# A change to a kernel

A Trainium2 kernel in Tile. Each change is traced through the code before it is run; then its result is given, and at the end why.

## The inputs

From the reference program:

~~~python
kernel_name = 'mk_hybrid_d1_jaxref_r4_895a68'
~~~

The reference program's inputs, by name, type and shape:

~~~text
L0_attn_a_x: float32 [2, 2048, 256]
L0_attn_a_wq: float32 [256, 256]
L0_attn_a_wk: float32 [256, 256]
L0_attn_a_wv: float32 [256, 256]
L0_attn_a_wo: float32 [256, 256]
L0_attn_b_Wqk: float32 [256, 512]
L0_attn_b_bqk: float32 [512]
L0_attn_b_Wgate: float32 [256, 16]
L0_attn_b_bgate: float32 [16]
L0_attn_b_Wproj: float32 [256, 256]
L0_attn_b_bproj: float32 [256]
L0_ffn_gate_w: float32 [8, 256]
L0_ffn_w1: float32 [8, 256, 256]
L0_ffn_w2: float32 [8, 256, 256]
~~~

## The kernel

This version passes the check below. Parts that the changes do not touch are left out, as marked.

~~~python
from contextlib import ExitStack
import concourse.bass as bass
import concourse.tile as tile
from concourse import mybir
from concourse._compat import with_exitstack
F32 = mybir.dt.float32
I32 = mybir.dt.int32
BF16 = mybir.dt.bfloat16
AF = mybir.ActivationFunctionType
ALU = mybir.AluOpType
AX = mybir.AxisListType
PSUM = bass.MemoryType.PSUM
DRAM = bass.MemoryType.DRAM
P = 128
B, S, D = 2, 2048, 256
N = B * S
NT = N // P
GT = 4
NG = NT // GT
GW = GT * P
BG = NG // B
NC = D // P
H, HD = 16, 16
HW = HD + 1
EPS_LN = 1e-5
EPS_ATTN = 1e-6
E, F = 8, 256
CAP = N // E
THRESHOLD = 0.9
XR = D + E
NROW = N + CAP
PAD = 256
# ... lines 33 to 41 left out
TOK = D4 + D + H
# ... lines 43 to 45 left out
def _constants():
# ... lines 47 to 49 left out
    parts, first, two, sel = {}, {}, {}, {}
# ... lines 51 to 89 left out
    at, all_parts, cols = {}, [], 0
# ... lines 91 to 96 left out
        at[place] = (begin, cols - begin)
    return np.ascontiguousarray(np.concatenate(all_parts, 1)), at
@with_exitstack
def hybrid_kernel(ctx: ExitStack, tc: tile.TileContext, x, wq, wk, wv, wo, wqk, bqk, wgate, bgate, wproj, bproj,
                  gate_wt, w1t, w2t, consts, out, at):
    nc = tc.nc
    cpool = ctx.enter_context(tc.tile_pool(name="const", bufs=1))
    xpool = ctx.enter_context(tc.tile_pool(name="x", bufs=1))
    dpool = ctx.enter_context(tc.tile_pool(name="dram", bufs=1, space=DRAM))
# ... lines 106 to 110 left out
    def part(t, name):
        o, n = at[name]
        return t[:, o : o + n]
    def weight(src, name, cols, queue, pool=cpool):
# ... lines 115 to 117 left out
    cst = constants(cpool, "parts", F32, nc.scalar)
    two = cpool.tile([P, at["two"][1]], BF16, name="cst_two")
    def con(name):
        return part(cst, name)
    ident = con("ident")
    ident_bf, mask_sb = part(two, "ident_bf"), part(two, "window")
    xt = x.rearrange("b s d -> (b s) d").rearrange("(g n p) d -> g p n d", p=P, n=GT)
    xg = []
# ... lines 126 to 130 left out
    zeros = cpool.tile([P, XR], F32, name="zeros")
# ... lines 132 to 149 left out
        for to, n in ((0, C4), (C4, P - C4)):
# ... lines 151 to 159 left out
    class Norm:
        def __init__(self, pool, xin, n=GT, tag=""):
            self.pool, self.xin, self.n, self.tag = pool, xin, n, tag
            self.stats = pool.tile([P, n, 6], F32, name="ln_stats", tag=f"ln_stats{tag}")
            self.mv = pool.tile([P, n, 2], F32, name="ln_mv", tag=f"ln_mv{tag}")
            self.rstd = pool.tile([P, n], F32, name="ln_rstd", tag=f"ln_rstd{tag}")
        def measure(self, i):
            nc.vector.bn_stats(self.stats[:, i, :], self.xin[:, i, :])
            nc.vector.bn_aggr(self.mv[:, i, :], self.stats[:, i, :])
        def scale(self):
            nc.vector.tensor_scalar_add(self.rstd, self.mv[:, :, 1], EPS_LN)
            nc.gpsimd.tensor_tensor(self.rstd, self.rstd, con("neg_half")[:, 0 : self.n], ALU.pow)
        def apply(self, xn, i):
            nc.vector.tensor_scalar(xn[:, i, 0:D], self.xin[:, i, :], self.mv[:, i, 0:1], self.rstd[:, i : i + 1],
                                    ALU.subtract, ALU.mult)
        def apply_scalar(self, xn, tiles):
            if tiles:
                shift = self.pool.tile([P, self.n], F32, name="ln_shift", tag=f"ln_shift{self.tag}")
                nc.vector.scalar_tensor_tensor(shift, self.mv[:, :, 0], -1.0, self.rstd, ALU.mult, ALU.mult)
            for i in tiles:
                nc.scalar.activation(xn[:, i, 0:D], self.xin[:, i, :], AF.Identity, bias=shift[:, i : i + 1],
                                     scale=self.rstd[:, i : i + 1])
    def transposed(pool, psum, xn, copies=None, n=GT):
        xnT = pool.tile([P, NC, GW], F32, name="xnT", tag="xnT")[:, :, 0 : n * P]
        for c in range(NC):
            pt = psum.tile([P, GW], F32, name="xnT_ps", tag="mm")[:, 0 : n * P]
# ... lines 186 to 192 left out
    def warm(psum, data, n):
        ps = psum.tile([P, D], F32, name="warm_ps", tag="mm")
        for _ in range(n):
            nc.tensor.matmul(ps, data[:, 0:P], data[:, 0:D], start=True, stop=True)
# ... lines 197 to 199 left out
    def measure(of, g, *tiles):
        if g in of:
            for i in tiles:
                of[g].norm.measure(i)
    def linear_attention(route):
        with ExitStack() as st:
            one = st.enter_context(tc.tile_pool(name="la_one", bufs=1))
            wk_sb, wq_sb = (weight(w, f"{n}_sb", D, nc.scalar, one) for w, n in ((wk, "wk"), (wq, "wq")))
            fst = constants(one, "first", F32, nc.scalar)
# ... lines 209 to 211 left out
            mm = st.enter_context(tc.tile_pool(name="la_mm", bufs=3, space=PSUM))
            sc = st.enter_context(tc.tile_pool(name="la_sc", bufs=1, space=PSUM))
            pkv = st.enter_context(tc.tile_pool(name="la_kv", bufs=1, space=PSUM))
            nil = zeros[:, 0:1].to_broadcast([P, GW])
            vms = []
            for n in range(3):
                vm = one.tile([P, 544], F32, name=f"vm{n}")
                nc.gpsimd.memset(vm, 0.0)
                vms.append(vm)
            groups, routes = {}, {}
            class Group:
                def __init__(self, g):
                    self.g, self.begun = g, {}
                    self.norm = Norm(pool, xg[g])
                def normalize(self, on_scalar=()):
                    self.xn = pool.tile([P, GT, XR], F32, name="la_xn", tag="xn", bufs=1)
                    for i in range(GT):
                        if i not in on_scalar:
                            self.norm.apply(self.xn, i)
                    self.norm.apply_scalar(self.xn, on_scalar)
                def transposes(self, copies="ACT"):
                    self.xnT = transposed(pool, mm, self.xn, copies)
                def project(self, w, hf):
                    ps = mm.tile([P, GW], F32, name="qk_ps", tag="mm")
                    for c in range(NC):
                        nc.tensor.matmul(ps, w[:, c, hf * P : (hf + 1) * P], self.xnT[:, c, :],
                                         start=(c == 0), stop=(c == NC - 1))
                    r = pool.tile([P, GW], F32, name="f_relu", tag="f_relu")
                    e = pool.tile([P, GW], F32, name="f_exp", tag="f_exp")
                    nc.scalar.activation(r, ps, AF.Relu)
                    nc.scalar.activation(e, ps, AF.Exp)
                    return r, e
                def feature(self, dst, of):
                    r, e = self.begun.pop(of)
                    nc.vector.scalar_tensor_tensor(dst, e, 1.0, r, ALU.min, ALU.add)
                def keys(self, hf):
                    if hf == 0:
                        self.kT = pool.tile([P, 2, GW], F32, name="kT", tag="kT")
                        self.z = pool.tile([P, 2, GW], F32, name="z", tag="z", bufs=1)
                        self.zl = pool.tile([P, 2], F32, name="z_last", tag="z_last")
                    self.begun["k"] = self.project(wk_sb, hf)
                def key_sums(self, hf):
                    self.feature(self.kT[:, hf, :], "k")
                    init = 0.0 if self.g % BG == 0 else groups[self.g - 1].zl[:, hf : hf + 1]
                    nc.vector.tensor_tensor_scan(self.z[:, hf, :], self.kT[:, hf, :], nil, init, ALU.add, ALU.add)
                    nc.gpsimd.tensor_copy(self.zl[:, hf : hf + 1], self.z[:, hf, GW - 1 : GW])
                def queries(self, hf):
                    if hf == 0:
                        self.qT = pool.tile([P, 2, GW], F32, name="qT", tag="qT", bufs=1)
                    self.begun["q"] = self.project(wq_sb, hf)
                def products(self, hf, engine=nc.gpsimd):
                    self.feature(self.qT[:, hf, :], "q")
                    engine.tensor_tensor(self.z[:, hf, :], self.qT[:, hf, :], self.z[:, hf, :], ALU.mult)
                def normalizers(self):
                    d_ps = mm.tile([P, P], F32, name="den_ps", tag="mm")
                    hr = part(fst, "head_rows").rearrange("p (h r) -> p h r", h=2)
                    for hf in range(2):
                        for i in range(GT):
                            nc.tensor.matmul(d_ps[32 * i : 32 * i + 32, :], hr[:, hf, :],
                                             self.z[:, hf, i * P : (i + 1) * P], start=(hf == 0), stop=(hf == 1))
                    self.den = pool.tile([P, P], F32, name="den", tag="den")
                    nc.vector.tensor_scalar_add(self.den, d_ps, EPS_ATTN)
                    nc.vector.reciprocal(self.den, self.den)
                def divide(self):
                    rh = part(fst, "row_heads").rearrange("p (i h c) -> p i h c", i=GT, h=2)
                    self.qd = qd = pool.tile([P, 2, GW], F32, name="qd", tag="qd")
                    r_ps = [mm.tile([P, GW], F32, name="rden_ps", tag="mm") for _ in range(2)]
                    for hf in range(2):
                        for i in range(GT):
                            nc.tensor.matmul(r_ps[hf][:, i * P : (i + 1) * P], rh[:, i, hf, :], self.den, start=True,
                                             stop=True)
                    for hf in range(2):
                        nc.vector.tensor_tensor(qd[:, hf, :], r_ps[hf], self.qT[:, hf, :], ALU.mult)
                def masked_queries(self, both=False):
                    self.qm = qm = pool.tile([P, 2, 2, GW], F32, name="qm", tag="qm")
                    for par in range(2):
                        o = at["parity"][0] + par
                        if par and both:
# ... lines 290 to 295 stand in the diff
            def finished(g, i):
                if g < NG - 1:
                    if i == 0:
                        routes[g] = route(g, mm)
                    routes[g].norm.measure(i)
                    done = routes[g] if i == GT - 1 else None
                else:
                    if i == 0:
                        end["xr"] = pool.tile([P, GT, XR], F32, name="xr_end", tag="xn", bufs=1)
                    if i % 2 == 0:
                        tails.append(route(g, mm, i, 2, end["xr"]))
                    tails[-1].norm.measure(i % 2)
                    done = tails[-1] if i % 2 else None
                if done:
                    done.store()
                    done.norm.scale()
            class Tile:
                def __init__(self, g, i):
                    self.g, self.i = g, i
                    self.tok = slice(i * P, (i + 1) * P)
                def scores(self):
                    own, tok = groups[self.g], self.tok
                    self.s_ps = s_ps = [sc.tile([P, 4, P], F32, name=f"s_ps{j}", tag=f"sc{j}") for j in range(4)]
                    for hf in range(2):
                        for j in range(4):
                            rows = slice(32 * j, 32 * j + 32)
                            nc.tensor.matmul(s_ps[j][:, 2 * hf : 2 * hf + 2, :], own.kT[rows, hf, tok],
                                             own.qm[rows, :, hf, tok], start=True, stop=True)
                def masks(self):
                    s_ps = self.s_ps
                    causal = part(fst, "causal").unsqueeze(1).to_broadcast([P, 4, P])
                    self.at_sb = []
                    for j in range(4):
                        a = pool.tile([P, 4, P], F32, name="a_sb", tag=f"a{j}")
                        if j == 3:
                            raw = pool.tile([P, 4, P], F32, name="a_raw", tag="a_raw")
                            nc.scalar.copy(raw, s_ps[j])
                            nc.gpsimd.tensor_tensor(a, raw, causal, ALU.mult)
                        else:
                            nc.vector.tensor_tensor(a, s_ps[j], causal, ALU.mult)
                        self.at_sb.append(a)
                def values(self):
                    own, tok = groups[self.g], self.tok
                    v_ps = mm.tile([P, D], F32, name="v_ps", tag="mm")
                    for c in range(NC):
                        nc.tensor.matmul(v_ps, own.xnT[:, c, tok], wv_sb[:, c, :], start=(c == 0), stop=(c == NC - 1))
                    self.vm = vm = vms[(self.g * GT + self.i) % 3]
                    for par in range(2):
# ... lines 344 to 349 stand in the diff
                    self.kt = pool.tile([P, NC, P], F32, name="k_tok", tag="k_tok")
                    nc.scalar.copy(self.kt, k_ps)
                def outputs(self):
                    g, i, vm = self.g, self.i, self.vm
                    qd = groups[g].qd
                    first = g % BG == 0 and i == 0
                    last = g % BG == BG - 1 and i == GT - 1
                    oT_ps = mm.tile([P, 2, P], F32, name="oT_ps", tag="mm")
                    if not first:
                        for hf in range(2):
                            nc.tensor.matmul(oT_ps[:, hf, :], carried["state"][:, hf, :], qd[:, hf, self.tok],
                                             start=(hf == 0), stop=False, skip_group_check=True)
                    for hf in range(2):
                        for par in range(2):
                            for j in range(4):
                                o = par * D + (4 * hf + j) * 32
                                nc.tensor.matmul(oT_ps[32 * j : 32 * j + 32, hf, :], vm[:, o : o + 32],
                                                 self.at_sb[j][:, 2 * hf + par, :],
                                                 start=(first and hf == 0 and par == 0), stop=(hf == 1 and par == 1),
                                                 skip_group_check=True)
                    self.oT = pool.tile([P, NC, P], F32, name="oT", tag="oT")
                    nc.scalar.copy(self.oT, oT_ps)
                    if not last:
                        if first:
                            carried["sums"] = pkv.tile([P, 2, P], F32, name="st_ps", tag="kv")
                        st_ps = carried["sums"]
                        pairs = vm.rearrange("p (a b) -> p a b", a=2)[:, :, 0:D].rearrange(
                            "p a (q s e) -> p q a s e", s=2, e=HD)[:, :, :, 0, :]
                        for hf in range(2):
                            nc.tensor.matmul(st_ps[:, hf, :].rearrange("p (q a e) -> p q a e", a=2, e=HD),
                                             self.kt[:, hf, :], pairs[:, 4 * hf : 4 * hf + 4, :, :],
                                             start=(first and hf == 0), stop=True, skip_group_check=True)
                        carried["state"] = state = spool.tile([P, 2, P], F32, name="state", tag="state")
                        nc.vector.tensor_tensor(state, st_ps,
                                                part(fst, "heads").unsqueeze(1).to_broadcast([P, 2, P]), ALU.mult)
                def project(self):
                    y_ps = mm.tile([P, D], F32, name="wo_ps", tag="mm")
                    for c in range(NC):
                        nc.tensor.matmul(y_ps, self.oT[:, c, :], wo_sb[:, c, :], start=(c == 0), stop=(c == NC - 1))
                    x = xg[self.g][:, self.i, :]
# ... lines 390 to 396 stand in the diff
                elif i == 2:
# ... lines 398 to 404 stand in the diff
                    call(groups, coming, "masked_queries")
                if i == 0:
                    call(routes, past - 1, "probabilities")
                    if coming + 1 < NG:
                        groups[behind] = Group(behind)
                    measure(groups, behind, 0, 1)
                elif i == 1:
# ... lines 412 to 422 stand in the diff
                    call(groups, coming, "keys", 0)
                elif i == 1:
                    call(routes, past, "normalize", range(GT))
                    call(groups, coming, "queries", 0)
# ... lines 427 to 445 stand in the diff
                    call(groups, coming, "keys", 1)
                elif i == 1:
                    call(groups, coming, "products", 0)
                    call(groups, coming, "queries", 1)
                    measure(groups, behind, 2)
                elif i == 2:
                    measure(groups, behind, 3)
                    if behind in groups:
                        groups[behind].norm.scale()
# ... lines 455 to 499 stand in the diff
                tails[1].pairs(nc.vector)
                tails[1].ranks()
    landed = mybir.DependencyInfo(mybir.DependencyClass.Sync, mybir.DependencyReason.DATA)
    order = mybir.DependencyInfo(mybir.DependencyClass.NoSync, mybir.DependencyReason.SCHED_ONLY)
    def router(st, acc, name):
        rows = dpool.tile([NROW, XR], F32, name=f"rows_{name}")
        for k in range(N, NROW, P):
            nc.sync.dma_start(out=rows[k : k + P, :], in_=zeros)
            nc.sync.dma_start(out=acc[k : k + P, :], in_=zeros[:, 0:D])
        acc_t = acc[0:N, :].rearrange("(g n p) d -> g p n d", p=P, n=GT)
        rows_t = rows[0:N, :].rearrange("(g n p) d -> g p n d", p=P, n=GT)
        pool = st.enter_context(tc.tile_pool(name=f"mr_{name}", bufs=1))
        score = pool.tile([P, 2, NT // 2, E], F32, name="score")
        class Route:
            def __init__(self, g, psum, first=0, n=GT, xr=None):
                self.g, self.psum, self.first, self.n, self.xr = g, psum, first, n, xr
                self.tiles = slice(first, first + n)
                self.norm = Norm(pool, xg[g][:, self.tiles, :], n, first or "")
            def store(self):
                nc.sync.dma_start(out=acc_t[self.g, :, self.tiles, :], in_=self.norm.xin)
            def normalize(self, on_scalar=()):
                if self.xr is None:
                    self.xr = pool.tile([P, GT, XR], F32, name="xr", tag="xr")
                self.xr = self.xr[:, self.tiles, :]
                for i in range(self.n):
                    if i not in on_scalar:
                        self.norm.apply(self.xr, i)
                self.norm.apply_scalar(self.xr, on_scalar)
            def transposes(self, copies=None):
                self.xnT = transposed(pool, self.psum, self.xr, copies, self.n)
            def logits(self):
                lt_ps = self.psum.tile([P, P], F32, name="lt_ps", tag="mm")[0 : 32 * self.n]
                for c in range(NC):
                    for i in range(self.n):
                        nc.tensor.matmul(lt_ps[32 * i : 32 * i + 32, :], gate_sb[:, c, :],
                                         self.xnT[:, c, i * P : (i + 1) * P], start=(c == 0), stop=(c == NC - 1))
                self.lt = pool.tile([P, P], F32, name="lt", tag="lt")[0 : 32 * self.n]
                nc.scalar.copy(self.lt, lt_ps)
            def probabilities(self):
                n = self.n
                l_ps = self.psum.tile([P, n, 32], F32, name="l_ps", tag="mm")
                nc.tensor.transpose(l_ps.rearrange("p i r -> p (i r)"), self.lt, ident[0 : 32 * n, 0 : 32 * n])
                l_ps = l_ps[:, :, 0:E]
                mx = pool.tile([P, n], F32, name="r_max", tag=f"r_max{n}")
                nc.vector.reduce_max(mx, l_ps, axis=AX.X)
                ex = pool.tile([P, n, E], F32, name="r_exp", tag=f"r_exp{n}")
                nc.vector.tensor_tensor(ex, l_ps, mx.unsqueeze(2).to_broadcast([P, n, E]), ALU.subtract)
                nc.scalar.activation(ex, ex, AF.Exp)
                self.ex = ex
            def normalized(self):
                ex, n = self.ex, self.n
                sums = pool.tile([P, n], F32, name="r_sum", tag=f"r_sum{n}")
                nc.vector.reduce_sum(sums, ex, axis=AX.X)
                nc.vector.reciprocal(sums, sums)
                self.pr = pool.tile([P, n, E], F32, name="probs", tag=f"probs{self.first or n}")
                nc.vector.tensor_tensor(self.pr, ex, sums.unsqueeze(2).to_broadcast([P, n, E]), ALU.mult)
                nc.gpsimd.tensor_copy(self.xr[:, :, D:XR], self.pr)
                nc.sync.dma_start(out=rows_t[self.g, :, self.tiles, :], in_=self.xr)
            def pairs(self, engine=nc.gpsimd):
                n = self.n
                mine = self.pr.unsqueeze(3).to_broadcast([P, n, E, E])
                theirs = self.pr.unsqueeze(2).to_broadcast([P, n, E, E])
                bef = pool.tile([P, GT, 2, E, E], F32, name="bef", tag="bef")[:, 0:n]
# ... lines 563 to 565 left out
                engine.tensor_tensor(tie.rearrange("p i a b -> p i (a b)"), tie.rearrange("p i a b -> p i (a b)"),
                                     con("earlier").unsqueeze(1).to_broadcast([P, n, E * E]), ALU.mult)
                engine.tensor_tensor(bef[:, :, 0], bef[:, :, 0], tie, ALU.add)
                engine.tensor_tensor(bef[:, :, 1], bef[:, :, 0], theirs, ALU.mult)
                self.bef = bef
            def ranks(self):
                both = pool.tile([P, GT, 2, E], F32, name="both", tag="both")[:, 0 : self.n]
                nc.vector.reduce_sum(both, self.bef, axis=AX.X)
                rank, front = both[:, :, 0, :], both[:, :, 1, :]
                nc.vector.tensor_scalar(front, front, THRESHOLD, -16.0, ALU.is_ge, ALU.mult)
                nc.vector.scalar_tensor_tensor(rank, rank, 1.0, self.pr, ALU.add, ALU.subtract)
                t = (self.g * GT + self.first) // 2
                half = score[:, :, t : t + self.n // 2, :].rearrange("p h t e -> p t h e")
                nc.vector.tensor_tensor(half, front.rearrange("p (t h) e -> p t h e", h=2),
                                        rank.rearrange("p (t h) e -> p t h e", h=2), ALU.subtract)
        return Route, rows, score
    def experts(acc, name, rows, score):
        with ExitStack() as st:
            pool = st.enter_context(tc.tile_pool(name=f"mx_{name}", bufs=2))
            one = st.enter_context(tc.tile_pool(name=f"mo_{name}", bufs=1))
            mm = st.enter_context(tc.tile_pool(name=f"mm_{name}", bufs=4, space=PSUM))
            yp = st.enter_context(tc.tile_pool(name=f"my_{name}", bufs=2, space=PSUM))
            sm = st.enter_context(tc.tile_pool(name=f"ms_{name}", bufs=2, space=PSUM))
# ... lines 589 to 592 left out
            r_ps = sm.tile([P, 2, P], F32, name="r_ps", tag="sm")
# ... lines 594 to 648 left out
            runs, masks = [], []
# ... lines 650 to 706 left out
                row = pool.tile([P, GT], F32, name="row", tag="row")
# ... lines 708 to 737 left out
            for e in range(E):
# ... lines 739 to 751 left out
                for b in range(GT):
# ... lines 753 to 758 left out
                    add = nc.gpsimd.indirect_dma_start(
# ... lines 760 to 763 left out
                    for other in added:
                        tc.add_manual_dep(add.ins, other.ins.name, landed, reason="sums of the expert before")
# ... lines 766 to 770 left out
    def windowed_attention(src, added, route):
        src_t = src[0:N, :].rearrange("(g n p) d -> g p n d", p=P, n=GT)
        with ExitStack() as st:
            one = st.enter_context(tc.tile_pool(name="wa_one", bufs=1))
            pool = st.enter_context(tc.tile_pool(name="wa", bufs=2))
            kpool = st.enter_context(tc.tile_pool(name="wa_k", bufs=2))
            mm = st.enter_context(tc.tile_pool(name="wa_mm", bufs=4, space=PSUM))
# ... lines 778 to 790 left out
            class Group:
                def __init__(self, g):
                    self.g, self.first = g, g % BG == 0
                    self.past = groups.get(g - 1)
                def begin(self):
                    self.norm = Norm(pool, xg[self.g])
                def normalize(self, on_scalar=()):
                    self.xn = pool.tile([P, GT, XR], F32, name="wa_xn", tag="xn", bufs=1)
                    for i in range(GT):
                        if i not in on_scalar:
                            self.norm.apply(self.xn, i)
                    self.norm.apply_scalar(self.xn, on_scalar)
# ... lines 803 to 805 left out
                def transposes(self, copies="ACT"):
                    self.xnT = transposed(pool, mm, self.xn, copies)
                    self.tk = kpool.tile([P, GT, TOK], F32, name="tk", tag="tk")
                    self.own = self.tk[:, :, D4 + C4 : D4 + D]
                def by_token(self, i):
                    ps = mm.tile([P, TOK], F32, name="tk_ps", tag="mm")
# ... lines 812 to 815 left out
                def by_channel(self, m):
                    ps = mm.tile([P, GW], F32, name="wqk_ps", tag="mm")
                    for c in range(NC):
                        nc.tensor.matmul(ps, wf_sb[:, c, m, :], self.xnT[:, c, :], start=(c == 0), stop=(c == NC - 1))
                    if m == 0:
                        self.qm = pool.tile([P, 2, GW], F32, name="wqm", tag="wqm")
                        for par in range(2):
                            o = at["parity_q"][0] + par
                            nc.scalar.activation(self.qm[:, par, :], ps, AF.Identity, bias=bq[:, par : par + 1],
                                                 scale=cst[:, o : o + 1])
                    else:
                        nc.scalar.activation(self.kT[:, PAD : PAD + GW], ps, AF.Identity, bias=bf_sb[:, 1:2])
                def keys_before(self):
                    self.kT = kpool.tile([P, PAD + GW], F32, name="wkT", tag="wkT")
# ... lines 830 to 833 left out
                def shifts(self, a=0, z=GT):
                    own, past = self.own, self.past
# ... lines 836 to 847 left out
                def values(self):
                    tk = self.tk
                    vm = vms[self.g % 3]
                    pairs = tk[:, :, D4 : D4 + C4].rearrange("p i (q s e) -> p i q s e", s=2, e=HD)
# ... lines 852 to 860 left out
                def gates_begin(self):
                    self.gl = gl = pool.tile([P, GT, H], F32, name="gl", tag="gl")
                    gm = pool.tile([P, GT], F32, name="gm", tag="gm")
                    logits = self.tk[:, :, D4 + D : TOK]
# ... lines 865 to 914 left out
            class Tile:
                def __init__(self, g, i):
                    self.g, self.i, self.t = g, i, (g % BG) * GT + i
                def scores(self):
                    i, t = self.i, self.t
                    kT, qm = groups[self.g].kT, groups[self.g].qm
# ... lines 921 to 950 left out
                def maxima(self):
# ... lines 952 to 957 left out
                    self.den = pool.tile([P, H4], F32, name="wden", tag="wden")
# ... lines 959 to 966 left out
                def transpose(self, k):
                    o, w = ((0, 3), (3, 4), (7, 2))[k]
                    skip = max(0, 2 - self.t) if k == 0 else max(0, 1 - self.t) if k == 1 else 0
                    ps = mm.tile([P, w, P], F32, name="pt_ps", tag="mm")
                    for n in range(skip, w):
                        nc.tensor.transpose(ps[:, n, :], self.pr[:, (o + n) * P : (o + n + 1) * P], ident)
                    pt = pool.tile([P, w, P], F32, name="pt", tag=f"pt{k}")
# ... lines 974 to 1018 left out
                def project(self):
                    y_ps = mm.tile([P, D], F32, name="pj_ps", tag="mm")
                    for c in range(NC):
                        nc.tensor.matmul(y_ps, self.cT[:, c, :], wproj_sb[:, c, :], start=(c == 0), stop=(c == NC - 1))
                    x = xg[self.g][:, self.i, :]
                    nc.vector.tensor_tensor(x, y_ps, x, ALU.add)
# ... lines 1025 to 1128 left out
            for g in range(NG):
                for n in ([slice(i, i + 1) for i in range(GT)] if g == 0 else [slice(0, GT)]):
                    load = nc.sync.dma_start(out=xg[g][:, n, :], in_=src_t[g, :, n, :])
                    for add in added:
                        tc.add_manual_dep(load.ins, add.ins.name, landed, reason="sums of the last expert")
            with tc.manual_schedule(engines=ORDERED):
                ready = one.tile([P, 1], F32, name="ready")
# ... lines 1136 to 1193 left out
        route, rows, score = router(st, mid, "a")
# ... lines 1195 to 1197 left out
        route, rows, score = router(st, out, "b")
# ... lines 1199 to 1207 left out
    consts, at = _constants()
# ... lines 1209 to 1226 left out
~~~

## The check

Each version is built for the chip and then run in the instruction-level simulator with its race detector on. The run must end, and the outputs must be finite and agree with the reference within bounds. A version can fail by a data race, a semaphore race, a deadlock, NaN or inf, wrong values, a read of memory that it has not written, or a refusal by the build. The simulator fills memory that was never written with NaN and refuses most reads of bytes that still belong to an earlier tile. Tile gives a tile its slot at its first write; tiles of one tag take their slots in the order in which the code first writes them, while other ready work may be reordered; a deadlock over slots is found when the kernel is built.

## Change 1, to the kernel above

~~~diff
--- before.py
+++ after.py
@@ -290,6 +290,77 @@
                             nc.vector.tensor_scalar(qm[:, par, :, :], self.qd, cst[:, o : o + 1], None, ALU.mult)
                         else:
                             nc.scalar.activation(qm[:, par, :, :], self.qd, AF.Copy, scale=cst[:, o : o + 1])
+            class Part:
+                def __init__(self, own, a, z):
+                    self.own, self.a, self.n = own, a, z - a
+                    self.cols = slice(a * P, z * P)
+                    self.norm = Norm(pool, xg[0][:, a:z, :], z - a, f"_from{a}")
+                def normalize(self, on_scalar):
+                    xn = self.own.xn[:, self.a : self.a + self.n, :]
+                    for i in range(self.n):
+                        if i not in on_scalar:
+                            self.norm.apply(xn, i)
+                    self.norm.apply_scalar(xn, on_scalar)
+                    self.xn = xn
+                def transposes(self):
+                    xnT = self.own.xnT[:, :, self.cols]
+                    for c in range(NC):
+                        pt = mm.tile([P, GW], F32, name="xnT_ps", tag="mm")[:, 0 : self.n * P]
+                        for i in range(self.n):
+                            nc.tensor.transpose(pt[:, i * P : (i + 1) * P], self.xn[:, i, c * P : (c + 1) * P], ident)
+                        if c:
+                            nc.vector.tensor_copy(xnT[:, c, :], pt)
+                        else:
+                            nc.scalar.copy(xnT[:, c, :], pt)
+                def project(self, name, hf, relu=nc.scalar):
+                    w = wk_sb if name == "k" else wq_sb
+                    ps = mm.tile([P, GW], F32, name="qk_ps", tag="mm")[:, 0 : self.n * P]
+                    for c in range(NC):
+                        nc.tensor.matmul(ps, w[:, c, hf * P : (hf + 1) * P], self.own.xnT[:, c, self.cols],
+                                         start=(c == 0), stop=(c == NC - 1))
+                    r = pool.tile([P, GW], F32, name="f_relu", tag="f_relu")[:, 0 : self.n * P]
+                    e = pool.tile([P, GW], F32, name="f_exp", tag="f_exp")[:, 0 : self.n * P]
+                    nc.scalar.activation(e, ps, AF.Exp)
+                    if relu is nc.vector:
+                        nc.vector.tensor_scalar(r, ps, 0.0, None, ALU.max)
+                    else:
+                        nc.scalar.activation(r, ps, AF.Relu)
+                    self.own.begun[name, hf] = r, e
+                def features(self, name, hf):
+                    to = self.own.kT if name == "k" else self.own.qT
+                    self.own.feature(to[:, hf, self.cols], (name, hf))
+                def key_sums(self, hf):
+                    z = self.own.sums
+                    init = z[:, hf, self.a * P - 1 : self.a * P] if self.a else 0.0
+                    nc.vector.tensor_tensor_scan(z[:, hf, self.cols], self.own.kT[:, hf, self.cols],
+                                                 zeros[:, 0:1].to_broadcast([P, self.n * P]), init, ALU.add, ALU.add)
+                def products(self):
+                    nc.vector.tensor_tensor(self.own.z[:, :, self.cols], self.own.qT[:, :, self.cols],
+                                            self.own.sums[:, :, self.cols], ALU.mult)
+                def normalizers(self):
+                    rows = 32 * self.n
+                    d_ps = mm.tile([P, P], F32, name="den_ps", tag="mm")[0:rows]
+                    hr = part(fst, "head_rows").rearrange("p (h r) -> p h r", h=2)
+                    for hf in range(2):
+                        for i in range(self.n):
+                            n = self.a + i
+                            nc.tensor.matmul(d_ps[32 * i : 32 * i + 32, :], hr[:, hf, :],
+                                             self.own.z[:, hf, n * P : (n + 1) * P], start=(hf == 0), stop=(hf == 1))
+                    self.den = pool.tile([P, P], F32, name="den", tag="den")[0:rows]
+                    nc.vector.tensor_scalar_add(self.den, d_ps, EPS_ATTN)
+                    nc.vector.reciprocal(self.den, self.den)
+                def divide(self, hf):
+                    rh = part(fst, "row_heads").rearrange("p (i h c) -> p i h c", i=GT, h=2)
+                    r_ps = mm.tile([P, GW], F32, name="rden_ps", tag="mm")[:, 0 : self.n * P]
+                    for i in range(self.n):
+                        nc.tensor.matmul(r_ps[:, i * P : (i + 1) * P], rh[0 : 32 * self.n, i, hf, :], self.den, start=True,
+                                         stop=True)
+                    nc.vector.tensor_tensor(self.own.qd[:, hf, self.cols], r_ps, self.own.qT[:, hf, self.cols], ALU.mult)
+                def masked_queries(self, hf):
+                    qd, qm = (t[..., hf, self.cols] for t in (self.own.qd, self.own.qm))
+                    o = at["parity"][0]
+                    nc.scalar.activation(qm[:, 0], qd, AF.Copy, scale=cst[:, o : o + 1])
+                    nc.vector.tensor_scalar(qm[:, 1], qd, cst[:, o + 1 : o + 2], None, ALU.mult)
             carried = {"state": None, "sums": None}
             tails = []
             end = {}
@@ -344,6 +415,8 @@
                         to = vm[:, par * D : par * D + D].rearrange("p (q s e) -> p q s e", s=2, e=HD)
                         nc.scalar.copy(to[:, :, par, :],
                                        v_ps.rearrange("p (q s e) -> p q s e", s=2, e=HD)[:, :, par, :])
+                    if self.g % BG == BG - 1 and self.i == GT - 1:
+                        return
                     k_ps = mm.tile([P, NC, P], F32, name="kt_ps", tag="mm")
                     for hf in range(2):
                         nc.tensor.transpose(k_ps[:, hf, :], own.kT[:, hf, tok], ident)
@@ -390,7 +463,8 @@
                     nc.vector.tensor_tensor(x, y_ps, x, ALU.add)
             def slot(g, i, now, last):
                 coming, behind, past = g + 1, g + 2, g - 1
-                if now:
+                begun = g == i == 0
+                if not begun:
                     now.scores()
                 if i == 1:
                     call(groups, coming, "key_sums", 1)
@@ -398,7 +472,7 @@
                     call(groups, coming, "products", 1)
                 elif i == 3:
                     call(groups, coming, "divide")
-                if now:
+                if not begun:
                     now.masks()
                     now.values()
                 if i == 3:
@@ -412,11 +486,8 @@
                     call(routes, past - 1, "pairs")
                 elif i == 2:
                     call(routes, past - 1, "ranks")
-                elif g < NG - 1:
+                else:
                     call(groups, behind, "normalize")
-                else:
-                    routes[past].probabilities()
-                    tails[0].normalize()
                 if last:
                     last.outputs()
                 if i == 0:
@@ -427,19 +498,13 @@
                 elif i == 2:
                     call(routes, past, "transposes", "ACT")
                     call(groups, coming, "normalizers")
-                elif g < NG - 1:
+                else:
                     call(routes, past, "logits")
-                else:
-                    tails[0].transposes()
                 if last:
                     last.project()
                     finished(last.g, last.i)
                 if g == NG - 1 and i == 2:
                     routes[past].logits()
-                elif g == NG - 1 and i == 3:
-                    tails[0].logits()
-                    routes[past].normalized()
-                    routes[past].pairs()
                 if i == 0:
                     call(routes, past - 1, "normalized")
                     call(groups, coming, "key_sums", 0)
@@ -455,45 +520,97 @@
                 else:
                     call(groups, behind, "transposes")
             with tc.manual_schedule(engines=ORDERED):
-                warm(mm, zeros, 5)
+                ready = one.tile([P, 1], F32, name="la_ready")
+                nc.scalar.activation(ready, zeros[:, 0:1], AF.Exp)
+                warm(mm, zeros, 6)
                 own, then = (groups.setdefault(g, Group(g)) for g in range(2))
-                measure(groups, 0, *range(GT))
-                own.norm.scale()
-                own.normalize((1, 3))
-                own.transposes(None)
-                measure(groups, 1, 0, 1)
-                own.keys(0)
-                own.queries(0)
-                own.key_sums(0)
-                own.products(0)
-                own.keys(1)
-                own.queries(1)
-                measure(groups, 1, 2, 3)
+                own.xn = pool.tile([P, GT, XR], F32, name="la_xn", tag="xn", bufs=1)
+                own.xnT = pool.tile([P, NC, GW], F32, name="xnT", tag="xnT")
+                own.kT = pool.tile([P, 2, GW], F32, name="kT", tag="kT")
+                own.qT = pool.tile([P, 2, GW], F32, name="qT", tag="qT", bufs=1)
+                own.z = pool.tile([P, 2, GW], F32, name="z", tag="z", bufs=1)
+                own.sums = one.tile([P, 2, GW], F32, name="first_sums")
+                own.zl = own.sums[:, :, GW - 1]
+                own.qd = pool.tile([P, 2, GW], F32, name="qd", tag="qd")
+                own.qm = pool.tile([P, 2, 2, GW], F32, name="qm", tag="qm")
+                one_tile, others = Part(own, 0, 1), Part(own, 1, GT)
+                one_tile.norm.measure(0)
+                one_tile.norm.scale()
+                others.norm.measure(0)
+                one_tile.normalize(())
+                one_tile.transposes()
+                others.norm.measure(1)
+                others.norm.measure(2)
+                others.norm.scale()
+                for hf in range(2):
+                    one_tile.project("k", hf, nc.vector)
+                others.normalize(range(GT - 1))
+                for hf in range(2):
+                    one_tile.features("k", hf)
+                    one_tile.project("q", hf, nc.vector)
+                others.transposes()
+                for hf in range(2):
+                    one_tile.key_sums(hf)
+                    one_tile.features("q", hf)
+                others.project("k", 0)
+                one_tile.products()
+                others.project("k", 1)
+                one_tile.normalizers()
+                others.features("k", 0)
+                measure(groups, 1, 0)
+                for hf in range(2):
+                    one_tile.divide(hf)
+                    one_tile.masked_queries(hf)
+                others.features("k", 1)
+                others.project("q", 0)
+                first = Tile(0, 0)
+                first.scores()
+                others.key_sums(0)
+                others.project("q", 1)
+                others.key_sums(1)
+                for hf in range(2):
+                    others.features("q", hf)
+                others.products()
+                first.masks()
+                first.values()
+                others.normalizers()
+                measure(groups, 1, 1, 2, 3)
                 then.norm.scale()
-                own.key_sums(1)
-                own.products(1, nc.vector)
-                own.normalizers()
+                for hf in range(2):
+                    others.divide(hf)
+                    others.masked_queries(hf)
                 then.normalize(range(GT))
                 then.transposes()
-                own.divide()
-                own.masked_queries(True)
                 nc.gpsimd.dma_start(out=two, in_=consts[:, at["two"][0] : sum(at["two"])])
                 last = None
                 for g in range(NG):
-                    for i in range(GT):
-                        now = Tile(g, i)
+                    for i in range(GT - 1 if g == NG - 1 else GT):
+                        now = Tile(g, i) if g or i else first
                         slot(g, i, now, last)
                         last = now
+                now, before = Tile(NG - 1, GT - 1), routes[NG - 2]
+                now.scores()
+                now.masks()
+                last.outputs()
+                now.values()
+                before.probabilities()
+                now.outputs()
+                tails[0].normalize()
+                last.project()
+                before.normalized()
+                tails[0].transposes()
+                before.pairs()
+                finished(last.g, last.i)
+                now.project()
+                finished(now.g, now.i)
+                tails[0].logits()
                 tails[0].probabilities()
-                last.outputs()
-                last.project()
-                finished(last.g, last.i)
+                tails[1].normalize()
+                tails[1].transposes()
                 tails[0].normalized()
-                tails[1].normalize((0,))
-                routes[NG - 2].ranks()
-                tails[1].transposes()
+                before.ranks()
+                tails[1].logits()
                 tails[0].pairs(nc.vector)
-                tails[1].logits()
                 tails[1].probabilities()
                 tails[0].ranks()
                 tails[1].normalized()
~~~

### Trace

1. The hunks in order.
- Hunk 1 adds `Part`, which does group 0's work on a column range. It touches tags `ln_*_from0`, `ln_*_from1`, `mm`, `f_relu`, `f_exp`, `den`, and the tiles `own.xn`, `xnT`, `kT`, `qT`, `z`, `sums`, `qd`, `qm`.
- Hunk 2: `values` returns before `kt` for the last tile of a batch.
- Hunks 3 and 4: `begun` skips `scores`, `masks`, `values` for tile (0,0).
- Hunks 5 to 7 remove the `g == NG - 1`, `i == 3` branches from `slot`.
- Hunk 8 adds `la_ready` and a sixth warm matmul, rewrites the prologue, drops slot (7,3) and reorders the tail.

2. Constants: N=4096, NT=32, NG=8, BG=4, GW=512. `Part(own, 0, 1)` has n=1, columns 0:128. `Part(own, 1, 4)` has n=3, columns 128:512.

3. Hunk 2. `kt` is read only under `if not last:` in `outputs`. `last` is the condition of the early return, tiles (3,3) and (7,3). No reader remains for those two.

4. Unused tiles. `Group(0)` still allocates `ln_stats`, `ln_mv`, `ln_rstd` with the empty tag and never writes them. A tile gets its slot at first write, so they take none. Part tags differ from Group 1's. `others.normalize(range(3))` allocates `shift` [P,3] under `ln_shift_from1`, written before the activations read it. `one_tile.normalize(())` makes no `shift`.

5. Do `f_relu` and `f_exp` need more slots than before? The line that creates `pool` is left out. `kT` of a group and of the coming group are live together, and other tiles override with `bufs=1`, which implies at least 2. The old prologue ran `keys(0)`, `queries(0)` before any `feature`, also two live pairs. Pair sequence, o for `one_tile`, t for `others`:
- o.k0, o.k1 written: 2 live.
- features o.k0, then o.q0; features o.k1, then o.q1: never above 2.
- features o.q0, o.q1: 0 live.
- t.k0, t.k1: 2 live; features t.k0 and t.k1 free both.
- t.q0, t.q1: 2 live; both `features("q", hf)` follow.
Each reader is issued before the write that reuses its slot, so two slots suffice. The keys `(name, hf)` in `begun` are popped once each per `Part`.

6. `mm` has 3 slots. o `pt` c0, c1 are copied at once. Each `project` tile is read by both of its consumers inside the call. `d_ps` and `r_ps` are consumed in their own calls. In `first.values()`, `v_ps` and `k_ps` are copied at once. No `mm` tile waits on a reader placed later in program order. `s_ps` from `first.scores()` stays live until `first.masks()` in pool `sc`; the next `scores` is tile (0,1), later. Banks stay 3+4+1=8.

7. A bank conflict in `project` with `relu=nc.vector`? ScalarE reads `ps` for Exp and VectorE reads it for max. The Trainium skill, "PSUM — Partial Sum Buffer", states that two engines reading one bank and quadrant at once collide. Both accesses are to one pool tile under Tile, which serializes same-bank pairs of different engines within a tensor. The pair is ordered. `tensor_scalar` has a single PSUM input and an fp32 SBUF output.

8. `key_sums`. For o, `init` is 0.0 and columns 0:128 of `sums` are written. For t, `init` is `sums[:, hf, 127:128]`, written by `one_tile.key_sums(hf)` earlier. The output 128:512 does not overlap it. `products` writes `own.z`, not `sums`, so column 127 is still the raw running sum. Group 1 reads `zl[:, hf : hf + 1]` = `sums[:, hf, 511]`, written by `others.key_sums` before slot (0,0). All SBUF inputs start at partition 0.

9. `products` reads both halves. o: features q0, q1 and key_sums 0, 1 precede it. t: `key_sums(0)`, `key_sums(1)` and both q features precede `others.products()`. `others.key_sums(hf)` follows `others.features("k", hf)`.

10. `normalizers`, accumulation. For t: hf=0 writes quadrants 0, 1, 2 with `start=True`, each clearing its own quadrant only; hf=1 accumulates onto each. Reads cover `[0:rows]`, 32 or 96 rows, all written. The o `den` is consumed by `one_tile.divide` before t's `den` is written.

11. `divide`. `den` holds local tile i at partitions 32i to 32i+32, and `rh[0 : 32 * n, i, hf, :]` uses the same local i. In the passing code `rh[:, i]` picks tile i's rows from `den`, whose tile i sits at 32i to 32i+32, so the rows cut off are other tiles' rows. The constant's values are left out. Both operands start at partition 0 with K=32 or 96. All matmuls into one `r_ps` start at row 0, so no two row tiles share the bank. Each has start and stop on disjoint columns; a later start clears bits, not data.

12. `masked_queries`. `qd[..., hf, cols]` is [P, cols]; `qm[..., hf, cols]` is [P, 2, cols] indexed by parity. `qm[:, 0]` takes `parity + 0`, `qm[:, 1]` takes `parity + 1`, as in `Group`. `first.scores()` reads `kT[rows, hf, 0:128]` and `qm[rows, :, hf, 0:128]`, all written by o for both hf. Columns 128:512 are disjoint; those of `qm` are written after that read.

13. Single-slot tags. `xn`: last read by `others.transposes()`, before `then.normalize`. `z`: last read by `others.normalizers()`, before group 1's `key_sums(0)`. `qT`: last read by `others.divide(1)`, before slot (0,1). `at_sb` and `kt` of tile (0,0) are read by `last.outputs()` in slot (0,1), after tile (0,1)'s `masks`; that is the two-live pattern of every slot.

14. Slots for g=7. The loop stops at i=2, so the `else` branches at i=3 run only for g<7, unchanged. After slot (7,2): tiles (7,0), (7,1) are finished, `tails[0]` is scaled, `routes[6].logits()` has run.

15. Tail, attention side. `last`=(7,2), `now`=(7,3). `now.masks()` then `last.outputs()`: two `a` tiles live. `vm` indices are 30%3=0 and 31%3=1. `now.outputs()` reads the state written by `last.outputs()`. `oT` of (7,2) is still live when (7,3)'s `oT` is written, since `last.project()` comes later: two slots of `pool`, per step 5. `finished(7,2)` appends `tails[1]` after `last.project()`; `finished(7,3)` follows `now.project()` and scales it.

16. Tail, router pool with `bufs=1`.
- `lt`: routes[6] read by `before.probabilities()` before `tails[0].logits()`; that one is read by `tails[0].probabilities()` before `tails[1].logits()`.
- `xnT`: `tails[0].logits()` precedes `tails[1].transposes()`.
- `r_exp2`: `tails[0].normalized()` precedes `tails[1].probabilities()`.
- `bef`: `before.ranks()` precedes `tails[0].pairs`; `tails[0].ranks()` precedes `tails[1].pairs`.
- `probs4`, and `probs2` for both tails (`first or n` is 2 twice): `tails[0].ranks()` reads it before `tails[1].normalized()` writes.
- `xr_end` takes tag `xn`, free since group 7's transposes.
No write precedes the last read of its slot.

17. Space. `first_sums` adds 2×512×4 = 4 KiB per partition, plus small norm tiles. The total cannot be formed, since other pools are left out. `la_ready` reads `zeros`, which `warm` already read.

18. No printed line shows a fault. Open risks are the 4 KiB of SBUF and the unseen depth of `pool`. The riskiest new access is the scan seed `z[:, hf, self.a * P - 1 : self.a * P]`, closed by `z = self.own.sums` with `products` writing to `own.z`. The version should pass.

Verdict before the run: it passes the check (chance of passing: 80 in 100).

### Result

The version passed the check. It also gave the right result on a Trainium2 chip.

## Why change 1 passed

A near version failed with a data race:

~~~text
PsumBankConflict: PSUM bank conflict (core 0): PE WRITE(rden_ps_367) and the earlier PE WRITE(rden_ps_367) both use PSUM bank 1, partitions 0-31, and nothing orders them: the earlier instruction is PE instruction #53 and engine PE is only synchronized with PE instructions through #52. PSUM collision: two Tensor Engine matmuls from different row tiles (stationary operands at SBUF partitions 0 and 32, tiling mode 32x128) write the same PSUM bank quadrant (partitions 0-127 and 0-127) without ordering. The PE array runs different row tiles of one tiling mode concurrently; on trn2 this is NRT error 1004 (PSUM_COLLISION) at 4 or more fp32 columns per matmul and silently wrong sums at 1-2 columns.
[cut]
~~~

From that version to this one:

~~~diff
--- before.py
+++ after.py
@@ -354,6 +354,5 @@
                     r_ps = mm.tile([P, GW], F32, name="rden_ps", tag="mm")[:, 0 : self.n * P]
                     for i in range(self.n):
-                        rows = slice(32 * i, 32 * i + 32)
-                        nc.tensor.matmul(r_ps[:, i * P : (i + 1) * P], rh[rows, i, hf, :], self.den[rows], start=True,
+                        nc.tensor.matmul(r_ps[:, i * P : (i + 1) * P], rh[0 : 32 * self.n, i, hf, :], self.den, start=True,
                                          stop=True)
                     nc.vector.tensor_tensor(self.own.qd[:, hf, self.cols], r_ps, self.own.qT[:, hf, self.cols], ALU.mult)
~~~

The weakest place is `Part.divide`, where `others` (n=3) issues three matmuls into one PSUM tile `r_ps`, a single bank. The passing lines are `rh[0 : 32 * self.n, i, hf, :]` and the whole `self.den`. Every matmul therefore starts at SBUF partition 0 with K=96 (K=32 for `one_tile`, one matmul). All sit on the same row tile and run in queue order, and the selector `rh[..., i, ...]` picks tile i's rows.

The near version sliced `rows = slice(32 * i, 32 * i + 32)` for both operands, so i=0, 1, 2 started at partitions 0, 32, 64. The message names `rden_ps_367` written twice, with stationary operands at partitions 0 and 32 in tiling mode 32x128: these are i=0 and i=1 of `others.divide`, since `one_tile.divide` issues one matmul per tile and `Group.divide` starts every matmul at partition 0.

The deciding rule comes from the message and from the Trainium skill, "PSUM — Partial Sum Buffer": different row tiles must not write the same PSUM bank at once, and software has to order them. Disjoint columns do not help. The two sources agree. The near version on a chip: not run.

`Tile.scores` also uses row tiles, `rows = slice(32 * j, 32 * j + 32)`, but each j has its own tile, tag `sc{j}`. The changed version gave the right result on a chip.

The trace in hindsight. Step 11 decided it: "All matmuls into one `r_ps` start at row 0, so no two row tiles share the bank." Step 1 miscounts the hunks: the diff has seven, hunks 5 and 6 remove the `g == NG - 1`, `i == 3` branches, and the prologue and tail are rewritten in hunk 7, not in a hunk 8. The verdict does not depend on this. Step 18 ranked the scan seed as the riskiest access; the near version's failure points to `divide`, which step 11 had closed.

Resting on left-out lines: steps 5, 13 and 15 inferred two slots for `pool` without its creating line; step 11 inferred the contents of `row_heads`; step 17 could not total SBUF. The pass settles these: the 4 KiB of `first_sums` fits, the slots suffice, and the cut `rh` gives right values.

To carry over. When a change narrows a matmul's contraction to fewer partitions inside a loop that writes one PSUM tile, check the start partition of the operands on each trip. Different 32-row starts are different row tiles and, in one tiling mode, must not write the same PSUM bank quadrant without ordering, even with disjoint output columns.
